# A change to a kernel

A Trainium2 kernel in raw Bass. Each change is traced through the code before it is run; then its result is given, and at the end why.

## The inputs

From the reference program:

~~~python
kernel_name = 'mk_gnn_preln_d4_gnn_r32_c21d67'
~~~

The reference program's inputs, by name, type and shape:

~~~text
x: float32 [3125, 64]
src: int32 [100000]
dst: int32 [100000]
edge_type_200: int32 [100000]
edge_type_8: int32 [100000]
edge_weight: float32 [100000]
L0_gnn_W: float32 [64, 64]
L1_gnn_W_node: float32 [64, 64]
L1_gnn_W_rel: float32 [64, 64]
L1_gnn_attvec: float32 [1, 192]
L1_gnn_rel_emb: float32 [200, 64]
L2_gnn_W: float32 [8, 64, 64]
L3_gnn_Wrel1: float32 [64, 32]
L3_gnn_brel1: float32 [32]
L3_gnn_Wroot1: float32 [64, 32]
L3_gnn_Wrel2: float32 [32, 64]
L3_gnn_brel2: float32 [64]
L3_gnn_Wroot2: float32 [32, 64]
L3_gnn_Wrel3: float32 [64, 64]
L3_gnn_brel3: float32 [64]
L3_gnn_Wroot3: float32 [64, 64]
L3_gnn_Wf1: float32 [129, 32]
L3_gnn_bf1: float32 [32]
L3_gnn_Wr1: float32 [32, 1]
L3_gnn_br1: float32 [1]
L3_gnn_Wf2: float32 [65, 32]
L3_gnn_bf2: float32 [32]
L3_gnn_Wr2: float32 [32, 1]
L3_gnn_br2: float32 [1]
~~~

## The kernel

This version passes the check below. Parts that the changes do not touch are left out, as marked.

~~~python
from contextlib import ExitStack
import concourse.bass as bass
from concourse import mybir
ALU = mybir.AluOpType
ACT = mybir.ActivationFunctionType
AX = mybir.AxisListType
F32 = mybir.dt.float32
F16 = mybir.dt.float16
BF16 = mybir.dt.bfloat16
I32 = mybir.dt.int32
U32 = mybir.dt.uint32
P = 128
N_NODES = 3125
N_EDGES = 100000
D = 64
N_REL = 200
N_TYPE = 8
H1 = 32
EH = 32
CH = -(-N_NODES // P)
NCH = CH + CH % 2
NP_ = NCH * P
FULL = N_NODES // P
TAIL = N_NODES - FULL * P
EP = 125
EC = N_EDGES // EP
HALF = EC // 2
RG = 4
SLOTS = 2 * RG
NB = CH * CH
G = 4
MAX_TILES = (N_EDGES + (P - 1) * NB) // P
# ... lines 33 to 39 stand in the diff
TW = 288
TD = 200
GW = 256
# ... lines 43 to 49 stand in the diff
    with ExitStack() as ctx:
        program(nc, ctx, i, out)
def program(nc, ctx, i, out):
    names = iter(range(10**6))
    def sb(name, shape, dt, at=ctx):
        return at.enter_context(nc.sbuf_tensor(f"{name}_{next(names)}", shape, dt))
    def sem(name):
        return ctx.enter_context(nc.semaphore(f"{name}_{next(names)}"))
    past = sem("past")
    rec = nc.dram_tensor("rec", [P * TILES, REC], F32, kind="Internal").ap()
    rows = nc.dram_tensor("rows", [3, TILES, P], F16, kind="Internal").ap()
    offs_d = nc.dram_tensor("offs_d", [5 * TROWS, P], I32, kind="Internal").ap()
    xw = nc.dram_tensor("xw", [N_TYPE * NP_, D], F32, kind="Internal").ap()
    acc = ctx.enter_context(nc.psum_tensor("acc", [P, 4 * BANK], F32))
    work = ctx.enter_context(nc.psum_tensor("work", [P, 4 * BANK], F32))
    lane = sb("lane", [P, 1], F32)
    lane_hi = sb("lane_hi", [P, 1], F32)
    iota_n = sb("iota_n", [P, P], F32)
    ident = sb("ident", [P, P], F32)
    zeros = sb("zeros", [P, BANK], BF16)
    src_lo = sb("src_lo", [P, TILES], F32)
    dst_lo = sb("dst_lo", [P, TILES], F32)
    weight = sb("weight", [P, TILES], F32)
    typed_src = sb("typed_src", [P, TILES], U32)
    offs = sb("offs", [1, 5, TROWS * P], I32)
    OFF_GS, OFF_GD, OFF_AD, OFF_AS, OFF_RS = range(5)
# ... lines 76 to 79 left out
    def bank_chunks(b):
        lo, hi = b * APB, min((b + 1) * APB, NCH)
        n = hi - lo
        return lo, hi, acc[:, b * BANK:b * BANK + n * AW].rearrange("p (c w) -> p c w", w=AW)
    with ExitStack() as edges:
# ... lines 85 to 89 left out
        before = sb("before", [P, P], BF16, edges)
        notbefore = sb("notbefore", [P, P], BF16, edges)
        counts = [work[:, 2 * half * BANK:2 * (half + 1) * BANK] for half in range(2)]
# ... lines 93 to 96 left out
        with ExitStack() as tmp, nc.Block() as block:
# ... lines 98 to 101 left out
            def _(sp):
                for n, name in enumerate(("src", "dst", "edge_type_200", "edge_type_8")):
                    sp.dma_start(raw[:, n, :], i[name].rearrange("(p c) -> p c", p=EP)).then_inc(s_in, 16)
                sp.dma_start(raw[:, 4, :].bitcast(F32), i["edge_weight"].rearrange("(p c) -> p c", p=EP)).then_inc(s_in, 16)
                sp.wait_ge(s_const, 3)
                sp.dma_start(xs[:, 0:FULL, :], i["x"][0:FULL * P, :].rearrange("(c p) d -> p c d", p=P)).then_inc(s_x, 16)
                sp.dma_start(xs[0:TAIL, FULL, :], i["x"][FULL * P:N_NODES, :]).then_inc(s_x, 16)
                sp.wait_ge(s_const, 5)
# ... lines 110 to 114 left out
                sp.wait_ge(s_pad, 16 * -(-TILES // PADS))
                sp.wait_ge(s_x, 32)
            @block.gpsimd
            def _(gp):
                for m in r_free:
                    gp.sem_inc(m, 1)
                gp.sem_inc(r_read, 2)
                gp.sem_inc(h_used, SLOTS)
# ... lines 123 to 157 left out
        with nc.Block() as block:
            @block.vector
            def _(ve):
                with ve.Fori(0, HALF // RG) as t:
                    for k in range(RG):
                        for half in range(2):
                            ve.wait_ge(h_used, SLOTS * t + 2 * k + half + 1)
                            ve.tensor_scalar(onehot[:, 2 * k + half, :], iota_b[0:EP, :],
                                             bucket[:, bass.ds(RG * t + (half * HALF + k), 1)], None, ALU.is_equal).then_inc(h_made, 1)
# ... lines 167 to 177 left out
        with ExitStack() as tmp:
# ... lines 179 to 196 left out
            with nc.Block() as block:
# ... lines 198 to 204 left out
                def _(ve):
                    n = 0
                    def step(op):
                        nonlocal n
                        op.then_inc(s_v, 1)
                        n += 1
                        ve.wait_ge(s_v, n)
# ... lines 212 to 246 left out
                    ve.sem_inc(s_t, 1)
                    ve.wait_ge(s_t, 2)
                    ve.tensor_copy(fld_t[:, :], work[0:5 * TROWS, 3 * BANK:3 * BANK + P]).then_inc(s_c, 1)
# ... lines 250 to 255 left out
                def _(sp):
                    sp.wait_ge(s_c, 1)
                    sp.dma_start(offs_d, fld_t[:, :]).then_inc(s_o, 16)
                    sp.wait_ge(s_o, 16)
                    sp.dma_start(offs[:, :, :], offs_d.rearrange("(o f t) p -> o f (t p)", o=1, f=5)).then_inc(s_o, 16)
                    sp.wait_ge(s_o, 32)
        with ExitStack() as tmp:
# ... lines 263 to 272 left out
            with nc.Block() as block:
                @block.vector
                def _(ve):
                    def mark(t, n):
                        ve.tensor_scalar(onehot[:, n % SLOTS, :], iota_b[0:EP, :],
                                         bucket[:, bass.ds(2 * RG * t + (n % 2 * HALF + n // 2), 1)], None,
                                         ALU.is_equal).then_inc(r_made, 1)
                    mark(0, 0)
                    mark(0, 1)
                    with ve.Fori(0, EC // CELLS) as t:
                        for n in range(CELLS):
# ... lines 284 to 288 left out
                            ve.tensor_tensor_reduce(junk[:, n % 4, :], onehot[:, k, :], running[k % 2][0:EP, 0:NB], 1.0, 0.0, ALU.mult,
                                                    ALU.add, place[:, g, at:at + 1]).then_inc(r_read, 1)
# ... lines 291 to 301 left out
                            ve.tensor_copy(staged[:, g, :, :].rearrange("p (h c) r -> p h c r", h=2),
                                           halves[:, :, bass.ds(2 * RG * t + RG * g, RG), :]).then_inc(r_staged[g], 1)
                @block.tensor
                def _(pe):
                    def add(which, n):
# ... lines 307 to 316 left out
                    with pe.Fori(0, EC // CELLS) as t:
                        for n in range(CELLS):
# ... lines 319 to 321 left out
                            add(before[0:EP, :], n).then_inc(r_ready, 1)
                @block.gpsimd
                def _(gp):
                    with gp.Fori(0, EC // CELLS) as t:
                        for g in range(2):
                            gp.wait_ge(r_staged[g], t + 1)
                            gp.sem_inc(past, 1)
# ... lines 329 to 332 left out
                def _(ac):
                    with ac.Fori(0, EC // CELLS) as t:
                        for g in range(2):
                            ac.wait_ge(r_sent[g], 16 * SLOTS * t + 16 * SLOTS)
                            ac.sem_inc(r_free[g], 1)
    with ExitStack() as tmp:
# ... lines 339 to 345 left out
        with nc.Block() as block:
            @block.sync
            def _(sp):
                sp.dma_start(allrec[:, :, :], rec.rearrange("(p t) r -> p t r", p=P)).then_inc(s_l, 16)
                for n, (a, b) in enumerate(spans):
                    sp.wait_ge(s_cp[n % 2], n // 2 + 1)
                    sp.dma_start(rows[:, a:b, :].rearrange("f t e -> t f e"),
                                 row_sb[0:b - a, n % 2, :].rearrange("t (f e) -> t f e", f=3)).then_inc(s_wr[n % 2], 16)
                for s in range(2):
                    sp.wait_ge(s_wr[s], 16 * ((len(spans) + 1 - s) // 2))
            @block.tensor
            def _(pe):
                pe.wait_ge(s_l, 16)
                for n, (a, b) in enumerate(spans):
                    pe.wait_ge(s_cp[n % 2], n // 2)
                    for f in range(3):
                        mm = pe.transpose(work[0:b - a, (n % 2) * BANK + f * P:(n % 2) * BANK + (f + 1) * P],
# ... lines 363 to 365 left out
            def _(ac):
                for n, (a, b) in enumerate(spans):
# ... lines 368 to 370 left out
                    ac.copy(row_sb[0:b - a, n % 2, :], work[0:b - a, (n % 2) * BANK:(n % 2) * BANK + 3 * P]).then_inc(s_cp[n % 2], 1)
# ... lines 372 to 378 left out
    edge_a = sb("edge_a", [P, TILES], F32)
    edge_b = sb("edge_b", [P, TILES], F32)
    t_src = sb("t_src", [P, NCH, TW], BF16)
    t_dst = sb("t_dst", [P, NCH, TD], BF16)
    cat = sb("cat", [P, NCH, P], F32)
    cat2 = sb("cat2", [P, NCH, P], F32)
    t_src_f = t_src[:, :, :].rearrange("p c w -> p (c w)")
    t_dst_f = t_dst[:, :, :].rearrange("p c w -> p (c w)")
    cat_f = [c[:, :, :].rearrange("p c w -> p (c w)") for c in (cat, cat2)]
    marks = sb("marks", [P, 2, 4, G * P], BF16)
    bcast = sb("bcast", [P, U, 3, G * P], F16)
    pick = sb("pick", [P, 2, G, P], BF16)
    pick_f = sb("pick_f", [P, 2, G, P], F32)
    near = sb("near", [P, 2, G], F32)
    msg = sb("msg", [P, 2, G, 3 * (D + 1)], BF16)
    msg_f = sb("msg_f", [P, 2, G, D + 1], F32)
    small = sb("small", [P, 2, 4, G], F32)
    wide = sb("wide", [P, 2, BANK], F32)
    iota_bf = sb("iota_bf", [P, P], BF16)
    biases = sb("biases", [P, 8, D], F32)
    w_sb = sb("w_sb", [P, BANK], F32)
    stat = sb("stat", [P, 2, NCH], F32)
    rel_f = sb("rel_f", [P, 2, D + 2], F32)
    rel_t = sb("rel_t", [P, 2, TD], BF16)
    gath = [work[:, 2 * s * BANK:2 * (s + 1) * BANK].rearrange("p (t w) -> p t w", w=GW) for s in range(2)]
    column = {"src": src_lo, "dst": dst_lo}
    acc_off = {"src": OFF_AS, "dst": OFF_AD}
    table_most = {OFF_GS: (CH - 1) * TW, OFF_GD: (CH - 1) * TD}
    ACC_MAX = (CH - 1) * AW + (CH - 1) // APB * (BANK - APB * AW)
    def offsets(eng, field, tile, regs, most):
        eng.load(regs, offs[0:1, field, bass.ds(tile, len(regs))])
        return [eng.snap(r, min_val=0, max_val=most) for r in regs]
    def clear_acc(pe):
        for b in range(4):
            pe.matmul(acc[:, b * BANK:(b + 1) * BANK], zeros[:, 0:P], zeros[:, :], start=True, stop=True)
    m_loaded = [sem(f"m_loaded{u}") for u in range(U)]
    m_marked, m_gathered, m_msg, m_picked, m_added, m_part, m_near, m_kept, m_sum = (
        [sem(f"m_{what}{s}") for s in range(2)]
        for what in ("marked", "gathered", "msg", "picked", "added", "part", "near", "kept", "sum"))
    m_step = sem("m_step")
    first_ones = m_marked + m_gathered + m_msg + m_picked + m_added + m_kept
    pass_sems = first_ones + m_loaded + m_part + m_near + m_sum + [m_step]
# ... lines 421 to 427 stand in the diff
        with nc.Block() as block:
            @block.gpsimd
            def _(gp):
                if counted["pass"]:
                    for m in pass_sems:
                        gp.sem_clear(m)
                for m in first_ones:
                    gp.sem_inc(m, 1)
# ... lines 436 to 484 stand in the diff
                        ve.wait_ge(m_msg[s], k + 1)
# ... lines 486 to 513 stand in the diff
                        ve.wait_ge(m_step, n0 + 2)
# ... lines 515 to 548 stand in the diff
            if kind == "maximum" or mlp is not None:
                @block.gpsimd
                def _(gp):
                    with gp.Fori(0, TURNS) as t:
                        for u in range(U):
                            g, s, k = U * t + u, u % 2, 2 * t + u // 2
                            if kind == "maximum":
                                gp.wait_ge(m_part[s], k + 1)
                                gp.tensor_copy(edge_a[:, bass.ds(G * g, G)], small[:, s, 0, :]).then_inc(m_kept[s], 1)
                            else:
                                gp.wait_ge(m_kept[s], k + 1)
                                gp.tensor_tensor(wide[:, s, 0:G * EH].rearrange("p (t h) -> p t h", h=EH),
                                                 share[:, bass.ds(G * g, G)].unsqueeze(2).to_broadcast([P, G, EH]),
                                                 mlp[0].unsqueeze(1).to_broadcast([P, G, EH]), ALU.mult).then_inc(m_part[s], 1)
            @block.scalar
            def _(ac):
                with ac.Fori(0, TURNS) as t:
                    for u in range(U):
                        g, s, k = U * t + u, u % 2, 2 * t + u // 2
                        if kind == "plain":
                            ac.wait_ge(m_gathered[s], k + 2)
                            ac.wait_ge(m_added[s], k + 1)
# ... lines 571 to 577 stand in the diff
                                factor = small[:, s, 1, :]
                                ac.activation(factor, small[:, s, 0, :], ACT.Exp).then_inc(m_near[s], 1)
                            else:
                                factor = near[:, s, :]
                                ac.copy(factor, share[:, bass.ds(G * g, G)]).then_inc(m_near[s], 1)
                            ac.wait_ge(m_near[s], k + 1)
                            ac.wait_ge(m_sum[s], k + 1)
                            ac.wait_ge(m_added[s], k + 1)
                            for j in range(G):
                                op = ac.activation(msg_f[:, s, j, 0:width], row_sums[s][:, j, :], ACT.Copy,
                                                   scale=factor[:, j:j + 1])
                            op.then_inc(m_msg[s], 1)
            @block.tensor
            def _(pe):
                regs = {f: [pe.alloc_register(f"{name}_{f}_{j}") for j in range(2 * G)] for f in kinds + [acc_off[into]]}
# ... lines 593 to 600 stand in the diff
                                rhs = table[:, first:first + n]
                            else:
                                most = TW if field == OFF_GS else TD
                                rhs = table[:, bass.ds(at[field][j], most)][:, first:first + n]
                            mm = pe.matmul(gath[s][:, j, col:col + n], marks[:, s, mark_n, j * P:(j + 1) * P], rhs,
                                           start=start, stop=stop)
                    mm.then_inc(m_gathered[s], 1)
                def add(at, s, k):
                    if kind == "maximum":
                        return
                    pe.wait_ge(m_msg[s], k + 2)
                    pe.wait_ge(m_picked[s], k + 2)
                    for j in range(G):
                        sums = acc[:, bass.ds(at[j], width)]
                        if kind == "plain":
                            for r in range(3):
                                mm = pe.matmul(sums, pick[:, s, j, :], msg[:, s, j, r * width:(r + 1) * width],
                                               start=False, stop=False, skip_group_check=True)
                        else:
                            mm = pe.matmul(sums, pick_f[:, s, j, :], msg_f[:, s, j, 0:width], start=False, stop=False,
                                           skip_group_check=True)
                    mm.then_inc(m_added[s], 1)
                if kind != "maximum":
                    clear_acc(pe)
                gather({f: offsets(pe, f, 0, regs[f][0:G], table_most[f]) for f in kinds}, 0, 0)
                with pe.Fori(0, TURNS) as t:
                    for h in range(U // 2):
                        first, k = G * (U * t + 2 * h), 2 * t + h
                        here = {f: offsets(pe, f, first + G, regs[f], table_most[f]) for f in kinds}
                        to = [0] * 2 * G
                        if kind != "maximum":
                            to = offsets(pe, acc_off[into], first, regs[acc_off[into]], ACC_MAX)
                        gather({f: here[f][0:G] for f in kinds}, 1, k)
                        add(to[0:G], 0, k)
                        gather({f: here[f][G:2 * G] for f in kinds}, 0, k + 1)
                        add(to[G:2 * G], 1, k)
# ... lines 637 to 642 left out
    with nc.Block() as block:
        @block.gpsimd
        def _(gp):
            for m in l_tp + l_in + l_xt + l_mm + l_out + l_back:
                gp.sem_inc(m, 1)
            gp.memset(edge_a[:, :], 0.0)
            gp.memset(edge_b[:, :], 0.0)
            gp.memset(cat[:, :, :], 0.0)
            gp.memset(cat2[:, :, :], 0.0)
            gp.memset(t_src[:, :, :], 0.0)
            gp.memset(t_dst[:, :, :], 0.0)
    def linear(name, x, k_dim, m, finish, store=None, chunks=NCH):
# ... lines 655 to 657 left out
        if store is not None:
# ... lines 659 to 661 left out
        with nc.Block() as block:
            @block.scalar
            def _(ac):
                with ac.Fori(0, chunks // 2) as t:
                    for s in range(2):
                        ac.wait_ge(l_tp[s], t + c0)
                        ac.copy(xt[:, s, 0, 0:k_dim], x(2 * t + s)).then_inc(l_in[s], 1)
                    for s in range(2):
                        ac.wait_ge(l_tp[s], t + c0 + 1)
                        ac.wait_ge(l_mm[s], t + c0)
                        ac.copy(xt[0:k_dim, s, 1, :], turned[s][0:k_dim, :]).then_inc(l_xt[s], 1)
            @block.tensor
            def _(pe):
                with pe.Fori(0, chunks // 2) as t:
# ... lines 676 to 679 left out
                    for s in range(2):
                        pe.wait_ge(l_xt[s], t + c0 + 1)
                        pe.wait_ge(l_out[s], t + c0)
                        pe.matmul(product[s], xt[0:k_dim, s, 1, :], w_sb[0:k_dim, 0:m], start=True, stop=True).then_inc(l_mm[s], 1)
# ... lines 684 to 691 left out
            if store is not None:
                @block.sync
                def _(sp):
                    with sp.Fori(0, chunks // 2) as t:
                        for s in range(2):
                            sp.wait_ge(l_out[s], t + c0 + 1)
                            store(sp, 2 * t + s, s).then_inc(l_sent[s], 16)
                        for s in range(2):
                            sp.wait_ge(l_sent[s], 16 * (t + sent0 + 1))
                            sp.sem_inc(l_back[s], 1)
# ... lines 702 to 705 left out
    def stepper(ve):
        def step(op):
            op.then_inc(s_ve, 1)
            counted["ve"] += 1
            ve.wait_ge(s_ve, counted["ve"])
        return step
    def split(ve, step, x, hi, mid, lo, rest):
        step(ve.tensor_copy(hi, x))
        step(ve.tensor_tensor(rest, x, hi, ALU.subtract))
        step(ve.tensor_copy(mid, rest))
        step(ve.tensor_tensor(lo, rest, mid, ALU.subtract))
# ... lines 717 to 739 left out
    def weights(loads):
        counted["load"] += 16 * len(loads)
        with nc.Block() as block:
            @block.sync
            def _(sp):
                for dest, what in loads:
                    sp.dma_start(dest, what).then_inc(s_ld, 16)
                sp.wait_ge(s_ld, counted["load"])
# ... lines 748 to 750 left out
    with nc.Block() as block:
        @block.vector
        def _(ve):
# ... lines 754 to 756 left out
            split(ve, step, hs[:, :, :], t_src[:, :, 0:D], t_src[:, :, W0:W0 + D], t_src[:, :, 2 * W0:2 * W0 + D], cat[:, :, 0:D])
            step(ve.tensor_copy(iota_bf[:, :], iota_n[:, :]))
    edge_pass("l0", [(0, False)], "dst", W0, [(0, OFF_GS, t_src_f, 0, 3 * W0, 0, True, True)], "plain")
    weights([(w_sb[0:D, 0:D], i["L0_gnn_W"])])
    counted["ac"] += 1
    with nc.Block() as block:
        @block.vector
        def _(ve):
            step = stepper(ve)
            for b in banks:
                lo, hi, a = bank_chunks(b)
                step(ve.tensor_tensor(hs[:, lo:hi, :], hs[:, lo:hi, :], a[:, :, 0:D], ALU.add))
# ... lines 769 to 771 left out
            step(ve.reciprocal(deg[:, :], stat[:, 0, :]))
        @block.scalar
        def _(ac):
            ac.wait_ge(s_ve, counted["sqrt"])
            ac.activation(stat[:, 0, :], deg[:, :], ACT.Sqrt).then_inc(s_ac, 1)
    linear("lin0", lambda c: chunk(hs, c, D), D, D,
           lambda ve, c, s, y: ve.tensor_scalar(chunk(cat, c, D), y, deg[:, bass.ds(c, 1)], None, ALU.mult))
    with nc.Block() as block:
        @block.scalar
        def _(ac):
            ac.activation(hs[:, :, :], cat[:, :, 0:D], ACT.Tanh)
    layernorm(lambda ve, step: step(ve.tensor_tensor(xs[:, :, :], xs[:, :, :], hs[:, :, :], ALU.add)))
    with nc.Block() as block:
        @block.vector
        def _(ve):
            ve.memset(cat2[:, 0:2, 0:D], 0.0)
    weights([(w_sb[0:D, 0:D], i["W_node_T"]), (w_sb[0:D, D:2 * D], i["W_rel_T"]),
             (cat2[:, 0, 0:D], i["L1_gnn_rel_emb"][0:P, :]), (cat2[0:N_REL - P, 1, 0:D], i["L1_gnn_rel_emb"][P:N_REL, :])]
            + [(biases[:, j, :], i["L1_gnn_attvec"][0:1, j * D:(j + 1) * D].to_broadcast([P, D])) for j in range(3)])
    linear("lin1", lambda c: chunk(hs, c, D), D, D, lambda ve, c, s, y: ve.tensor_copy(chunk(cat, c, D), y))
    with nc.Block() as block:
        @block.vector
        def _(ve):
            ve.tensor_copy(w_sb[0:D, 0:D], w_sb[0:D, D:2 * D])
    linear("linr", lambda c: chunk(cat2, c, D), D, D, lambda ve, c, s, y: ve.tensor_copy(chunk(rel_f, c, D), y), chunks=2)
    SP3 = 3 * W0
    with nc.Block() as block:
        @block.vector
        def _(ve):
            step = stepper(ve)
            tmp, tmp2 = cat2[:, :, 0:D], cat2[:, :, D:2 * D]
            step(ve.memset(t_dst[:, :, :], 0.0))
            step(ve.memset(t_dst[:, :, D:W0], 1.0))
            step(ve.memset(rel_t[:, :, :], 0.0))
            split(ve, step, cat[:, :, 0:D], t_dst[:, :, 0:D], t_dst[:, :, W0:W0 + D], t_dst[:, :, 2 * W0:2 * W0 + D], tmp)
            split(ve, step, rel_f[:, :, 0:D], rel_t[:, :, 0:D], rel_t[:, :, W0:W0 + D], rel_t[:, :, 2 * W0:2 * W0 + D], tmp[:, 0:2, :])
            for j, (rows_in, n, table, first) in enumerate(((cat, NCH, t_src, 0), (cat, NCH, t_dst, SP3), (rel_f, 2, rel_t, SP3))):
                step(ve.tensor_tensor(tmp[:, 0:n, :], rows_in[:, 0:n, 0:D], biases[:, j, :].unsqueeze(1).to_broadcast([P, n, D]), ALU.mult))
                step(ve.tensor_reduce(stat[:, 0, 0:n], tmp[:, 0:n, :], AX.X, ALU.add))
                split(ve, step, stat[:, 0, 0:n], table[:, 0:n, first], table[:, 0:n, first + 1], table[:, 0:n, first + 2], stat[:, 1, 0:n])
    rel_tf = flat(rel_t[:, :, :])
    edge_pass("l1max", [(0, False), (1, False), (2, False), (2, True)], "src", 0, [
        (0, OFF_GS, t_src_f, 0, 3, 0, True, False), (1, OFF_GD, t_dst_f, SP3, 3, 0, False, False),
        (2, None, rel_tf, SP3, 3, 0, False, False), (3, None, rel_tf, TD + SP3, 3, 0, False, True)], "maximum")
# ... lines 816 to 822 stand in the diff
                gp.sem_inc(m, 1)
    with nc.Block() as block:
        @block.scalar
        def _(ac):
            with ac.Fori(0, NCH // 2) as t:
                for s in range(2):
                    ac.wait_ge(x_tp[s], t + 1)
                    ac.copy(xt[:, s, 0, :], chunk(cat, 2 * t + s, P)).then_inc(x_in[s], 1)
        @block.tensor
        def _(pe):
            with pe.Fori(0, NCH // 2) as t:
                for s in range(2):
                    pe.wait_ge(x_in[s], t + 1)
                    pe.wait_ge(x_out[s], t + 1)
                    pe.transpose(work[:, s * BANK:s * BANK + P], xt[:, s, 0, :], ident[:, :]).then_inc(x_tp[s], 1)
        @block.vector
        def _(ve):
# ... lines 840 to 850 stand in the diff
        (0, OFF_GS, t_src_f, 0, 3, SP3, True, True)], "softmax")
    with nc.Block() as block:
        @block.vector
        def _(ve):
            step = stepper(ve)
            for b in banks:
                lo, hi, a = bank_chunks(b)
                step(ve.tensor_copy(hs[:, lo:hi, :], a[:, :, 0:D]))
                step(ve.tensor_scalar(deg[:, lo:hi], a[:, :, D], 1e-12, None, ALU.add))
            step(ve.reciprocal(deg[:, :], deg[:, :]))
            step(ve.tensor_tensor(hs[:, :, :], hs[:, :, :], deg[:, :].unsqueeze(2).to_broadcast([P, NCH, D]), ALU.mult))
    layernorm(lambda ve, step: step(ve.tensor_tensor(xs[:, :, :], xs[:, :, :], hs[:, :, :], ALU.add)))
    weights([(w_sb[0:D, :].rearrange("i (r h) -> i r h", r=N_TYPE), i["L2_gnn_W"].rearrange("r i h -> i r h"))])
    xw_rows = xw.rearrange("(r n) d -> n r d", r=N_TYPE)
    linear("lin2", lambda c: chunk(hs, c, D), D, N_TYPE * D, lambda ve, c, s, y: ve.tensor_copy(wide[:, s, :], y),
           store=lambda sp, c, s: sp.dma_start(xw_rows[bass.ds(P * c, P), :, :], wide[:, s, :].rearrange("p (r d) -> p r d", r=N_TYPE)))
    ty_idx = sb("ty_idx", [P, 2, G], U32)
    ty_msg = sb("ty_msg", [P, 2, G, D], F32)
    ty_chosen, ty_rows, ty_picked, ty_added = ([sem(f"ty_{what}{s}") for s in range(2)]
                                               for what in ("chosen", "rows", "picked", "added"))
    with nc.Block() as block:
        @block.gpsimd
        def _(gp):
            for m in ty_added:
                gp.sem_inc(m, 1)
    with nc.Block() as block:
        @block.vector
        def _(ve):
            with ve.Fori(0, GROUPS // 2) as t:
                for s in range(2):
                    g = 2 * t + s
                    ve.wait_ge(ty_added[s], t + 1)
                    ve.tensor_tensor(pick_f[:, s, :, :], iota_n[:, :].unsqueeze(1).to_broadcast([P, G, P]),
                                     dst_lo[:, bass.ds(G * g, G)].unsqueeze(2).to_broadcast([P, G, P]),
                                     ALU.is_equal).then_inc(ty_picked[s], 1)
        @block.scalar
        def _(ac):
            with ac.Fori(0, GROUPS // 2) as t:
                for s in range(2):
                    ac.wait_ge(ty_added[s], t + 1)
                    ac.copy(ty_idx[:, s, :], typed_src[:, bass.ds(G * (2 * t + s), G)]).then_inc(ty_chosen[s], 1)
        @block.gpsimd
        def _(gp):
            with gp.Fori(0, GROUPS // 2) as t:
                for s in range(2):
                    gp.wait_ge(ty_chosen[s], t + 1)
                    gp.sem_inc(past, 1)
                    for j in range(G):
                        gp.indirect_dma_start(out=ty_msg[:, s, j, :], out_offset=None, in_=xw,
                                              in_offset=bass.IndirectOffsetOnAxis(ap=ty_idx[:, s, j:j + 1], axis=0)).then_inc(ty_rows[s], 16)
        @block.tensor
        def _(pe):
            regs = [pe.alloc_register(f"ty_r{j}") for j in range(G)]
            clear_acc(pe)
            with pe.Fori(0, GROUPS // 2) as t:
                for s in range(2):
# ... lines 907 to 909 left out
                    for j in range(G):
                        mm = pe.matmul(acc[:, bass.ds(at[j], D)], pick_f[:, s, j, :], ty_msg[:, s, j, :], start=False, stop=False,
# ... lines 912 to 915 left out
    def add_sums(ve, step):
        for b in banks:
            lo, hi, a = bank_chunks(b)
            step(ve.tensor_tensor(xs[:, lo:hi, :], xs[:, lo:hi, :], a[:, :, 0:D], ALU.add))
    layernorm(add_sums)
    def conv_loads(n, k_dim, m):
        return [(w_sb[0:k_dim, 0:m], i[f"L3_gnn_Wrel{n}"]), (w_sb[k_dim:2 * k_dim, 0:m], i[f"L3_gnn_Wroot{n}"]),
                (biases[:, 0, 0:m], i[f"L3_gnn_brel{n}"].rearrange("(o m) -> o m", o=1).to_broadcast([P, m]))]
    def mlp_loads(n, k_dim):
        wf = i[f"L3_gnn_Wf{n}"]
        return [(w_sb[0:k_dim, 0:EH], wf[0:k_dim, :]), (w_sb[0:k_dim, EH:2 * EH], wf[k_dim:2 * k_dim, :]),
                (biases[:, 1, 0:EH], i[f"L3_gnn_bf{n}"].rearrange("(o m) -> o m", o=1).to_broadcast([P, EH])),
                (biases[:, 2, 0:EH], wf[2 * k_dim:2 * k_dim + 1, :].to_broadcast([P, EH])),
                (biases[:, 3, 0:EH], i[f"L3_gnn_Wr{n}"].rearrange("h o -> o h").to_broadcast([P, EH])),
                (biases[:, 3, EH:EH + 1], i[f"L3_gnn_br{n}"].rearrange("(o m) -> o m", o=1).to_broadcast([P, 1]))]
    def conv_tables(n, k_dim, net):
        if net:
            weights(mlp_loads(n, k_dim))
            linear(f"mlp{n}", lambda c: chunk(hs, c, k_dim), k_dim, 2 * EH,
                   lambda ve, c, s, y: ve.tensor_copy(chunk(cat, c, 2 * EH), y))
        with nc.Block() as block:
            @block.vector
            def _(ve):
                step = stepper(ve)
                rest = cat2[:, :, 0:k_dim]
                split(ve, step, hs[:, :, 0:k_dim], *(t_src[:, :, q * k_dim:(q + 1) * k_dim] for q in range(3)), rest)
                if net:
                    k3 = 3 * k_dim
                    rest = cat2[:, :, 0:EH]
                    split(ve, step, cat[:, :, 0:EH], *(t_src[:, :, k3 + q * EH:k3 + (q + 1) * EH] for q in range(3)), rest)
                    step(ve.tensor_tensor(cat[:, :, EH:2 * EH], cat[:, :, EH:2 * EH],
                                          biases[:, 1, 0:EH].unsqueeze(1).to_broadcast([P, NCH, EH]), ALU.add))
                    split(ve, step, cat[:, :, EH:2 * EH], *(t_dst[:, :, q * EH:(q + 1) * EH] for q in range(3)), rest)
    def conv(n, k_dim, m):
        weights(conv_loads(n, k_dim, m))
        with nc.Block() as block:
            @block.vector
            def _(ve):
                step = stepper(ve)
                for b in banks:
                    lo, hi, a = bank_chunks(b)
                    step(ve.tensor_copy(cat[:, lo:hi, 0:k_dim], a[:, :, 0:k_dim]))
                step(ve.tensor_copy(cat[:, :, k_dim:2 * k_dim], hs[:, :, 0:k_dim]))
        linear(f"conv{n}", lambda c: chunk(cat, c, 2 * k_dim), 2 * k_dim, m,
               lambda ve, c, s, y: ve.tensor_tensor(chunk(hs, c, m), y, biases[:, 0, 0:m], ALU.add))
        with nc.Block() as block:
            @block.vector
            def _(ve):
                ve.tensor_scalar(hs[:, :, 0:m], hs[:, :, 0:m], 0.0, None, ALU.max)
# ... lines 965 to 973 stand in the diff
    edge_pass("l3_3", [(0, False)], "dst", D, [(0, OFF_GS, t_src_f, 0, 3 * D, 0, True, True)], "weighted", share=edge_b)
    conv(3, D, D)
    with nc.Block() as block:
        @block.vector
        def _(ve):
            ve.tensor_tensor(xs[:, :, :], xs[:, :, :], hs[:, :, :], ALU.add)
    s_out = sem("s_out")
    with nc.Block() as block:
        @block.sync
        def _(sp):
            sp.dma_start(out[0:FULL * P, :].rearrange("(c p) d -> p c d", p=P), xs[:, 0:FULL, :]).then_inc(s_out, 16)
            sp.dma_start(out[FULL * P:N_NODES, :], xs[0:TAIL, FULL, :]).then_inc(s_out, 16)
            sp.wait_ge(s_out, 32)
def kernel(**inputs):
    import numpy as np
    import concourse.bacc as bacc
    from concourse import mybir
    from concourse.bass_utils import run_bass_kernel_spmd
    host = {name: np.ascontiguousarray(a) for name, a in inputs.items()}
    host["W_node_T"] = np.ascontiguousarray(host.pop("L1_gnn_W_node").T)
    host["W_rel_T"] = np.ascontiguousarray(host.pop("L1_gnn_W_rel").T)
    nc = bacc.Bacc("TRN2", target_bir_lowering=False, num_devices=1)
    arrays, aps = {}, {}
    for name, a in host.items():
        arrays[f"in_{name}"] = a
        aps[name] = nc.dram_tensor(f"in_{name}", a.shape, mybir.dt.from_np(a.dtype), kind="ExternalInput").ap()
    out = nc.dram_tensor("out", (N_NODES, D), mybir.dt.float32, kind="ExternalOutput").ap()
    build(nc, aps, out)
    return run_bass_kernel_spmd(nc, [arrays], core_ids=[0]).results[0]["out"]
~~~

## The check

Each version is built for the chip and then run in the instruction-level simulator with its race detector on. The run must end, and the outputs must be finite and agree with the reference within bounds. A version can fail by a data race, a semaphore race, a deadlock, NaN or inf, wrong values, a read of memory that it has not written, or a refusal by the build. The simulator fills memory that was never written with NaN and refuses most reads of bytes that still belong to an earlier tile.

## Change 1, to the kernel above

~~~diff
--- before.py
+++ after.py
@@ -33,7 +33,7 @@
 U = 4
 TURNS = -(-MAX_TILES // (U * G))
 GROUPS = U * TURNS
-TILES = (GROUPS + 1) * G
+TILES = (GROUPS + 2) * G
 TROWS = -(-TILES // P)
 PADS = 192
 REC = 8
@@ -43,7 +43,7 @@
 AW = 72
 BANK = 512
 APB = BANK // AW
-NEG = -1.0e30
+FAR = 2.0 ** 100
 EPS = 1e-5
 assert EP * EC == N_EDGES and EC % (4 * RG) == 0 and EP <= P
 def build(nc, i, out):
@@ -421,7 +421,10 @@
     x_in, x_tp, x_out = ([sem(f"x_{what}{s}") for s in range(2)] for what in ("in", "tp", "out"))
     counted = {"pass": 0, "linear": 0, "sent": 0, "load": 0, "ve": 0, "ac": 0}
     def edge_pass(name, fields, into, width, gathers, kind, share=None, mlp=None):
-        need_rows = sorted({f[0] for f in fields})
+        n_rows = 1 + max(f for f, _ in fields)
+        high_too = fields[-1][1]
+        assert fields == [(f, False) for f in range(n_rows)] + [(n_rows - 1, True)] * high_too
+        n_hid = 3 if 3 * (width + EH) <= GW else 2
         row_sums = [wide[:, s, BANK // 2:BANK].rearrange("p (t w) -> p t w", w=D)[:, :, 0:width] if width <= D
                     else wide[:, s, 0:G * width].rearrange("p (t w) -> p t w", w=width) for s in range(2)]
         kinds = sorted({gt[1] for gt in gathers if gt[1] is not None})
@@ -436,49 +439,73 @@
             if kind == "maximum":
                 @block.vector
                 def _(ve):
-                    ve.memset(cat[:, :, :], NEG)
-                    ve.memset(cat2[:, :, :], NEG)
+                    ve.memset(cat[:, :, :], FAR)
+                    ve.memset(cat2[:, :, :], FAR)
         counted["pass"] += 1
         with nc.Block() as block:
             @block.sync
             def _(sp):
                 def load(t, u):
-                    for f in need_rows:
-                        sp.dma_start(bcast[:, u, f, :], rows[f, bass.ds(G * (U * t + u), G), :].rearrange("(o t) e -> o (t e)", o=1)
-                                     .to_broadcast([P, G * P])).then_inc(m_loaded[u], 16)
+                    sp.dma_start(bcast[:, u, 0:n_rows, :],
+                                 rows[0:n_rows, bass.ds(G * (U * t + u), G), :].rearrange("(o f) t e -> o f (t e)", o=1)
+                                 .to_broadcast([P, n_rows, G * P])).then_inc(m_loaded[u], 16)
                 for u in range(U):
                     load(0, u)
                 with sp.Fori(1, TURNS) as t:
                     for u in range(U):
                         sp.wait_ge(m_marked[u % 2], 2 * t + u // 2)
                         load(t, u)
-                sp.wait_ge(m_marked[0], 2 * TURNS)
-                load(TURNS, 0)
+                for u in range(2):
+                    sp.wait_ge(m_marked[u], 2 * TURNS)
+                    load(TURNS, u)
             @block.vector
             def _(ve):
-                def mark(u, s, t, k):
-                    ve.wait_ge(m_loaded[u], 16 * len(need_rows) * (t + 1))
-                    ve.wait_ge(m_gathered[s], k + 1)
-                    for n, (f, high) in enumerate(fields):
-                        op = ve.tensor_scalar(marks[:, s, n, :], bcast[:, u, f, :], (lane_hi if high else lane)[:, 0:1], None,
+                def mark(t, u):
+                    if isinstance(t, int):
+                        u = u + U * t
+                        t, k = u // U, u // 2
+                    else:
+                        t, k = t + u // U, 2 * t + u // 2
+                    ve.wait_ge(m_loaded[u % U], 16 * t + 16)
+                    ve.wait_ge(m_gathered[u % 2], k + 1)
+                    op = ve.tensor_scalar(marks[:, u % 2, 0:n_rows, :], bcast[:, u % U, 0:n_rows, :], lane[:, 0:1], None, ALU.is_equal)
+                    if high_too:
+                        op = ve.tensor_scalar(marks[:, u % 2, n_rows, :], bcast[:, u % U, n_rows - 1, :], lane_hi[:, 0:1], None,
                                               ALU.is_equal)
-                    op.then_inc(m_marked[s], 1)
+                    op.then_inc(m_marked[u % 2], 1)
                 def choose(g, s, k):
-                    if kind == "maximum":
-                        ve.wait_ge(m_near[s], k + 1)
-                        for j in range(G):
-                            op = ve.tensor_scalar(pick[:, s, j, :], iota_bf[:, :], near[:, s, j:j + 1], NEG, ALU.not_equal, ALU.mult)
-                    else:
-                        ve.wait_ge(m_added[s], k + 1)
-                        op = ve.tensor_tensor((pick if kind == "plain" else pick_f)[:, s, :, :],
-                                              iota_n[:, :].unsqueeze(1).to_broadcast([P, G, P]),
-                                              column[into][:, bass.ds(G * g, G)].unsqueeze(2).to_broadcast([P, G, P]), ALU.is_equal)
-                    op.then_inc(m_picked[s], 1)
+                    ve.wait_ge(m_added[s], k + 1)
+                    ve.tensor_tensor((pick if kind == "plain" else pick_f)[:, s, :, :],
+                                     iota_n[:, :].unsqueeze(1).to_broadcast([P, G, P]),
+                                     column[into][:, bass.ds(G * g, G)].unsqueeze(2).to_broadcast([P, G, P]),
+                                     ALU.is_equal).then_inc(m_picked[s], 1)
                 def sum_parts(s):
                     return ve.tensor_reduce(row_sums[s], gath[s][:, :, 0:3 * width].rearrange("p t (q w) -> p t w q", q=3),
                                             AX.X, ALU.add)
-                def message(g, s, k):
+                def network_step(g, s, k, n):
+                    hid = wide[:, s, 0:G * EH].rearrange("p (t h) -> p t h", h=EH)
+                    add = wide[:, s, G * EH:2 * G * EH].rearrange("p (t h) -> p t h", h=EH)
+                    w_out, b_out, dest = mlp[1:]
+                    if n == 0:
+                        ve.wait_ge(m_sum[s], k + 1)
+                        ve.wait_ge(m_part[s], k + 1)
+                        op = ve.tensor_tensor(hid, hid, add, ALU.add)
+                    else:
+                        ve.wait_ge(m_step, 4 * g + n)
+                        if n == 1:
+                            op = ve.scalar_tensor_tensor(out=hid, in0=hid, scalar=0.0, in1=w_out.unsqueeze(1).to_broadcast([P, G, EH]),
+                                                         op0=ALU.max, op1=ALU.mult)
+                        elif n == 2:
+                            op = ve.tensor_reduce(small[:, s, 0, :], hid, AX.X, ALU.add)
+                        else:
+                            ve.sem_inc(m_kept[s], 1)
+                            op = ve.tensor_scalar(dest[:, bass.ds(G * g, G)], small[:, s, 0, :], b_out, None, ALU.add)
+                    op.then_inc(m_step, 1)
+                def group(t, u):
+                    g, s, k = U * t + u, u % 2, 2 * t + u // 2
                     if kind == "plain":
+                        choose(g, s, k)
+                        mark(t, u + 2)
                         return
                     ve.wait_ge(m_gathered[s], k + 2)
                     if kind == "weighted":
@@ -486,28 +513,29 @@
                         op = sum_parts(s)
                         if mlp is None:
                             op.then_inc(m_sum[s], 1)
+                            mark(t, u + 2)
+                            choose(g, s, k)
                             return
-                        w_row, w_out, b_out, dest = mlp
-                        n0 = 4 * g
-                        hid = wide[:, s, 0:G * EH].rearrange("p (t h) -> p t h", h=EH)
-                        add = wide[:, s, G * EH:2 * G * EH].rearrange("p (t h) -> p t h", h=EH)
-                        ve.tensor_reduce(add, gath[s][:, :, 3 * width:3 * width + 2 * EH].rearrange("p t (q h) -> p t h q", q=2),
+                        if u > 0:
+                            network_step(g - 1, 1 - s, 2 * t + (u - 1) // 2, 1)
+                        ve.tensor_reduce(wide[:, s, G * EH:2 * G * EH].rearrange("p (t h) -> p t h", h=EH),
+                                         gath[s][:, :, 3 * width:3 * width + n_hid * EH].rearrange("p t (q h) -> p t h q", q=n_hid),
                                          AX.X, ALU.add).then_inc(m_sum[s], 1)
-                        ve.wait_ge(m_sum[s], k + 1)
-                        ve.wait_ge(m_part[s], k + 1)
-                        ve.tensor_tensor(hid, hid, add, ALU.add).then_inc(m_step, 1)
-                        ve.wait_ge(m_step, n0 + 1)
-                        ve.scalar_tensor_tensor(out=hid, in0=hid, scalar=0.0, in1=w_out.unsqueeze(1).to_broadcast([P, G, EH]),
-                                                op0=ALU.max, op1=ALU.mult).then_inc(m_step, 1)
-                        ve.wait_ge(m_step, n0 + 2)
-                        ve.tensor_reduce(small[:, s, 0, :], hid, AX.X, ALU.add).then_inc(m_step, 1)
-                        ve.wait_ge(m_step, n0 + 3)
-                        ve.tensor_scalar(dest[:, bass.ds(G * g, G)], small[:, s, 0, :], b_out, None, ALU.add).then_inc(m_step, 1)
-                        ve.sem_inc(m_kept[s], 1)
+                        if u > 0:
+                            network_step(g - 1, 1 - s, 2 * t + (u - 1) // 2, 2)
+                        mark(t, u + 2)
+                        if u > 0:
+                            network_step(g - 1, 1 - s, 2 * t + (u - 1) // 2, 3)
+                        choose(g, s, k)
+                        network_step(g, s, k, 0)
+                        if u == U - 1:
+                            for n in range(1, 4):
+                                network_step(g, s, k, n)
                     elif kind == "maximum":
-                        n0 = (G + 2) * g
+                        n0 = (G + 1) * g
                         ve.wait_ge(m_kept[s], k + 1)
                         ve.tensor_reduce(small[:, s, 1, :], gath[s][:, :, 0:3], AX.X, ALU.add).then_inc(m_step, 1)
+                        mark(t, u + 2)
                         ve.wait_ge(m_step, n0 + 1)
                         ve.scalar_tensor_tensor(out=small[:, s, 0, :], in0=small[:, s, 1, :], scalar=0.2,
                                                 in1=small[:, s, 1, :], op0=ALU.mult, op1=ALU.max).then_inc(m_step, 1)
@@ -515,34 +543,33 @@
                         ve.sem_inc(m_part[s], 1)
                         ve.wait_ge(m_picked[s], k + 2)
                         for j in range(G):
-                            ve.wait_ge(m_step, n0 + 1 + j)
+                            if j >= 2:
+                                ve.wait_ge(m_step, n0 + 1 + j)
+                            elif j == 0:
+                                ve.wait_ge(m_msg[1 - s], k + 1 + s)
                             top = cat_f[j % 2][:, bass.ds(top_at[G * s + j], P)]
                             op = ve.scalar_tensor_tensor(out=top, in0=pick[:, s, j, :], scalar=small[:, s, 0, j:j + 1], in1=top,
-                                                         op0=ALU.add, op1=ALU.max)
-                            op.then_inc(m_step, 1)
-                        ve.sem_inc(m_msg[s], 1)
-                    elif kind == "softmax":
+                                                         op0=ALU.subtract, op1=ALU.min)
+                            op.then_inc(m_step if j < G - 1 else m_msg[s], 1)
+                    else:
                         ve.wait_ge(m_msg[s], k + 1)
-                        n0 = 2 * g
                         ve.tensor_reduce(small[:, s, 2, :], gath[s][:, :, 3 * width:3 * width + 3], AX.X, ALU.add).then_inc(m_step, 1)
-                        ve.wait_ge(m_step, n0 + 1)
+                        mark(t, u + 2)
+                        ve.wait_ge(m_step, 2 * g + 1)
                         ve.tensor_tensor(small[:, s, 0, :], edge_a[:, bass.ds(G * g, G)], small[:, s, 2, :],
                                          ALU.subtract).then_inc(m_part[s], 1)
                         sum_parts(s).then_inc(m_sum[s], 1)
                         ve.sem_inc(m_step, 1)
+                        choose(g, s, k)
                 if kind == "maximum":
                     max_regs = [ve.alloc_register(f"{name}_off{j}") for j in range(2 * G)]
-                mark(0, 0, 0, 0)
+                mark(0, 0)
+                mark(0, 1)
                 with ve.Fori(0, TURNS) as t:
                     for u in range(U):
                         if kind == "maximum" and u % 2 == 0:
                             top_at = offsets(ve, OFF_RS, G * (U * t + u), max_regs, (CH - 1) * P)
-                        if u + 1 < U:
-                            mark(u + 1, (u + 1) % 2, t, 2 * t + (u + 1) // 2)
-                        else:
-                            mark(0, 0, t + 1, 2 * t + 2)
-                        choose(U * t + u, u % 2, 2 * t + u // 2)
-                        message(U * t + u, u % 2, 2 * t + u // 2)
+                        group(t, u)
                 if kind == "maximum":
                     for r in max_regs:
                         ve.free_register(r)
@@ -571,7 +598,11 @@
                             ac.copy(msg[:, s, :, 0:3 * width], gath[s][:, :, 0:3 * width]).then_inc(m_msg[s], 1)
                         elif kind == "maximum":
                             ac.wait_ge(m_msg[s], k + 1)
-                            ac.copy(near[:, s, :], column[into][:, bass.ds(G * g, G)]).then_inc(m_near[s], 1)
+                            ac.activation(near[:, s, :], column[into][:, bass.ds(G * g, G)], ACT.Copy, scale=-FAR).then_inc(m_near[s], 1)
+                            ac.wait_ge(m_near[s], k + 1)
+                            for j in range(G):
+                                op = ac.activation(pick[:, s, j, :], iota_n[:, :], ACT.Abs, bias=near[:, s, j:j + 1], scale=FAR)
+                            op.then_inc(m_picked[s], 1)
                         else:
                             if kind == "softmax":
                                 ac.wait_ge(m_part[s], k + 1)
@@ -593,8 +624,6 @@
                 def gather(at, s, k):
                     pe.wait_ge(m_marked[s], k + 2)
                     pe.wait_ge(m_msg[s], k + 1)
-                    if mlp is not None:
-                        pe.wait_ge(m_kept[s], k + 1)
                     for j in range(G):
                         for mark_n, field, table, first, n, col, start, stop in gathers:
                             if field is None:
@@ -816,7 +845,7 @@
     with nc.Block() as block:
         @block.vector
         def _(ve):
-            ve.tensor_tensor(cat[:, :, :], cat[:, :, :], cat2[:, :, :], ALU.max)
+            ve.tensor_tensor(cat[:, :, :], cat[:, :, :], cat2[:, :, :], ALU.min)
         @block.gpsimd
         def _(gp):
             for m in x_tp + x_out:
@@ -840,11 +869,13 @@
             with ve.Fori(0, NCH // 2) as t:
                 for s in range(2):
                     ve.wait_ge(x_tp[s], t + 2)
-                    ve.tensor_reduce(stat[:, 0, bass.ds(2 * t + s, 1)], work[:, s * BANK:s * BANK + P], AX.X, ALU.max).then_inc(x_out[s], 1)
+                    ve.tensor_reduce(stat[:, 0, bass.ds(2 * t + s, 1)], work[:, s * BANK:s * BANK + P], AX.X, ALU.min).then_inc(x_out[s], 1)
     with nc.Block() as block:
         @block.vector
         def _(ve):
-            split(ve, stepper(ve), stat[:, 0, :], t_src[:, :, 0], t_src[:, :, 1], t_src[:, :, 2], stat[:, 1, :])
+            step = stepper(ve)
+            step(ve.tensor_scalar(stat[:, 0, :], stat[:, 0, :], -1.0, None, ALU.mult))
+            split(ve, step, stat[:, 0, :], t_src[:, :, 0], t_src[:, :, 1], t_src[:, :, 2], stat[:, 1, :])
     edge_pass("l1sum", [(0, False), (1, False), (2, False), (2, True)], "src", W0, [
         (1, OFF_GD, t_dst_f, 0, 3 * W0, 0, True, False),
         (2, None, rel_tf, 0, 3 * W0, 0, False, False), (3, None, rel_tf, TD, 3 * W0, 0, False, True),
@@ -965,9 +996,12 @@
     for n, k_dim, m, w, dest in ((1, D, H1, weight, edge_a), (2, H1, D, edge_a, edge_b)):
         conv_tables(n, k_dim, True)
         k3 = 3 * k_dim
-        edge_pass(f"l3_{n}", [(0, False), (1, False)], "dst", k_dim, [
-            (0, OFF_GS, t_src_f, 0, k3 + 2 * EH, 0, True, False), (0, OFF_GS, t_src_f, k3 + 2 * EH, EH, k3 + EH, False, False),
-            (1, OFF_GD, t_dst_f, 0, 2 * EH, k3, False, False), (1, OFF_GD, t_dst_f, 2 * EH, EH, k3 + EH, False, True)],
+        if k3 + 3 * EH <= GW:
+            gathers = [(0, OFF_GS, t_src_f, 0, k3 + 3 * EH, 0, True, False), (1, OFF_GD, t_dst_f, 0, 3 * EH, k3, False, True)]
+        else:
+            gathers = [(0, OFF_GS, t_src_f, 0, k3 + 2 * EH, 0, True, False), (0, OFF_GS, t_src_f, k3 + 2 * EH, EH, k3 + EH, False, False),
+                       (1, OFF_GD, t_dst_f, 0, 2 * EH, k3, False, False), (1, OFF_GD, t_dst_f, 2 * EH, EH, k3 + EH, False, True)]
+        edge_pass(f"l3_{n}", [(0, False), (1, False)], "dst", k_dim, gathers,
             "weighted", share=w, mlp=(biases[:, 2, 0:EH], biases[:, 3, 0:EH], biases[:, 3, EH:EH + 1], dest))
         conv(n, k_dim, m)
     conv_tables(3, D, False)
~~~

### Trace

1. The hunks in order.
   - `TILES` becomes `(GROUPS + 2) * G`, which sizes `rec`, `rows`, `src_lo` and similar tensors.
   - `NEG` gives way to `FAR = 2.0 ** 100`.
   - `need_rows` becomes `n_rows`/`high_too`/`n_hid`.
   - `cat` and `cat2` are filled with `FAR`. One DMA loads all rows of `bcast` slot u (`m_loaded[u]` +16), and two tail loads replace one.
   - `mark` runs two groups ahead and covers all rows in one op. `choose` loses its maximum branch. `network_step` spreads the four network ops (`m_step`, `m_kept`, `wide`, `small`).
   - `group` replaces `message`. The maximum branch uses subtract/min and 5 `m_step` per group.
   - ScalarE now writes `near` and `pick` for maximum and increments `m_picked`.
   - `gather` drops its `m_kept` wait.
   - The final combines use min, then a multiply by -1. The `l3_2` gathers become two matmuls.

2. Sizes. MAX_TILES = (100000 + 127*625)//128 = 1401, TURNS = 88, GROUPS = 352, TILES = 1416 (was 1412), TROWS = 12 both before and after. The pad count ceil(1416/192) = 8 is also unchanged. The last load starts at tile 4*(352+1) = 1412 and ends at 1416, inside `rows`. The furthest PE offset read ends at tile 1400+12 = 1412. SBUF growth is about 16 bytes per column array, too little to call for a sum. The filling of `rec` and the definition of `spans` are left out, so they are not judged.

3. The load. `rows[0:n_rows, ds, :]` becomes `o f (t e)`; t and e have steps 128 and 1 and merge to 512. It broadcasts to [P, n_rows, 512], matching `bcast[:, u, 0:n_rows, :]`. Each slot u has one load in flight and its own semaphore, as the Trainium skill's DMA page asks: only the full 16 means landed. Is a slot overwritten early? Group (t-1,u) is mark number 2(t-1)+u//2 of its parity, and `m_marked` starts at 1, so after that mark it is 2t+u//2, exactly the load's wait. For the tail, u=0 and 1 wait for 176, which is the mark of groups 348 and 349. That holds.

4. Lookahead of `mark`. Preamble: groups 0 and 1 wait for `m_loaded` 16 and `m_gathered` 1, the seeded value. At t=0, u=3: u+2=5 gives slot 1, t'=1, k=2; waits are `m_loaded[1]` >= 32 and `m_gathered[1]` >= 3, meaning seed plus groups 1 and 3. Group 3's gather precedes VectorE's processing of the group in every kind but plain, where `mark` itself waits for that gather. At t=87, u=3: slot 1, `m_loaded[1]` >= 16*89 = 1424, which is 89 loads including the tail. Marks of 352 and 353 both complete, so no DMA is left unwaited. With `high_too`, the increment sits on the second op of VectorE's FIFO, and plane `n_rows` is distinct from 0:n_rows. For l1max that is planes 0..2 plus 3, within 4. The assert holds for all printed field lists.

5. Does the plain kind deadlock? Group g: `choose` waits `m_added[s]` >= k+1, the add of g-2. PE issues add(g-2) before gather(g), and that add's message and pick came earlier. Then `mark` waits for gather g, whose mark was made in group g-2. ScalarE waits for gather g and add g-2. No cycle appears. Weighted without a network and softmax follow the same order; softmax adds two to `m_step` per group, and its wait 2g+1 matches. `row_sums[s]` is rewritten only after `m_msg[s]` >= k+1, so the earlier ScalarE read has ended.

6. Network steps. Group 0: sums, hidden reduce (`m_sum` 1), mark 2, choose, n=0 waits `m_sum` 1 and `m_part` 1, `m_step` becomes 1. Group 1: n=1 of group 0 waits 1, giving 2; n=2 waits 2, giving 3; n=3 waits 3, increments `m_kept[0]` to 2, giving 4; n=0 of group 1 gives 5. Group 2 waits 4*1+1 = 5. At u=3 the remaining three run in place, so each trip ends at a multiple of 16. GPSIMD's group 2 waits `m_kept[0]` >= 2, satisfied when n=2's read of `hid` is finished, so its overwrite is ordered. `add` at 128:256 is rewritten two groups later, behind waits on `m_step` beyond its n=0 read. `row_sums` occupies 256:512, disjoint.

7. The removed `m_kept` wait. What did it protect? `gath[s]` is read by `sum_parts` and the hidden reduce; the latter increments `m_sum`. ScalarE waits `m_sum[s]` >= k+1 before `m_msg`, and gather waits `m_msg[s]` >= k+1. Thus the PSUM reads are finished without `m_kept`. The two `gath` slots span different bank pairs, so reads of one while PE fills the other do not collide.

8. Gather shapes. l3_1: 192+96 = 288 > 256, the old form, `n_hid` 2. l3_2: 96+96 = 192, `n_hid` 3; the second matmul puts 96 columns at 96, all inside the first's 0:192, where the start matmul has set the bits, so they add. Table layout k3+q*EH and q*EH gives three equal parts, matching the q=3 reduce.

9. Maximum, values. `near` = -FAR*lo; `pick` = |FAR*iota + near|. FAR is a power of two, so a match gives exactly 0 and a mismatch at least 2^100 (up to about 2^107 for lanes below 128), finite in bf16 and fp32. `pick - score` is -score on a match and about FAR otherwise; min against FAR keeps minus the largest score. The later min, transpose, min and -1 restore the maximum; the operand order subtracts the score from `pick`. A node without edges holds -FAR, finite, and contributes 0 through a zero mark. Pointer bias with immediate scale is a legal ScalarE form.

10. Maximum, ordering. ScalarE waits `m_msg[s]` >= k+1, so the VectorE readers of `pick[s]` from g-2 are complete; it waits `m_near` k+1 between writing and reading `near`. VectorE waits `m_picked` k+2. `m_step` per group: reduce, leaky op, j=0,1,2, totalling 5 = G+1. For g=1: reduce gives 6, leaky 7, j=0 gives 8, j=1 gives 9; j=2 waits 8, j=3 waits 9, so same-buffer updates are ordered. Does j=1 follow the previous j=3 on `cat2`? The j=0 wait on `m_msg[1-s]`: g=1 (s=1,k=0) needs `m_msg[0]` >= 2, group 0's last update; g=2 (s=0,k=1) needs `m_msg[1]` >= 2, group 1's. The previous j=2 is covered by the wait n0+1. `small[:, s, 0]` is rewritten behind `m_kept`, which GPSIMD raises after its copy.

11. Weighing. No printed line shows a fault. The riskiest new access is the `cat2` read-modify-write of j=1 across groups, closed by `ve.wait_ge(m_msg[1 - s], k + 1 + s)`; next is the dropped `m_kept` wait, closed by `m_sum` before `m_msg`. Residual doubt is in the left-out preparation lines that depend on `TILES`. The forecast is a pass.

Verdict before the run: it passes the check (chance of passing: 84 in 100).

### Result

The version passed the check.

## Why change 1 passed

A near version failed with a data race:

~~~text
RaceCondition: Single-core race (core 0)
WRITE(wide_96) without proper synchronization with prior op READ(wide_96) which is DVE instruction #10029, but this WRITE is only synchronized with DVE instructions through #10027.
Prior Instruction I-5075 : DVE TensorReduce wait:S[m_step_125]>=R[DVE_tmp_5072] out=[dt.float32@small_95_set:[[32, 128], [1, 4]]] in=[dt.float32@wide_96_set:[[1024, 128], [32, 4], [1, 32]]] op=AluOpType.add axis=AxisListType.X  update:S[m_step_125]++1
[cut]
~~~

From that version to this one:

~~~diff
--- before.py
+++ after.py
@@ -499,8 +499,7 @@
                             op = ve.tensor_reduce(small[:, s, 0, :], hid, AX.X, ALU.add)
                         else:
+                            ve.sem_inc(m_kept[s], 1)
                             op = ve.tensor_scalar(dest[:, bass.ds(G * g, G)], small[:, s, 0, :], b_out, None, ALU.add)
                     op.then_inc(m_step, 1)
-                    if n == 2:
-                        ve.sem_inc(m_kept[s], 1)
                 def group(t, u):
                     g, s, k = U * t + u, u % 2, 2 * t + u // 2
~~~

The network's second reduce reads `hid`, the first 128 columns of `wide[:, s]`, while GPSIMD will overwrite those columns for the group two later as soon as `m_kept[s]` allows. This is the place where the near version broke.

In this version `ve.sem_inc(m_kept[s], 1)` stands in the last branch, behind `ve.wait_ge(m_step, 4 * g + n)` with n = 3. That value needs the increment which the reduce posts on completion, so the read has ended.

The near version put the `sem_inc` right after the reduce was issued. The Trainium skill's PSUM page states the rule: a sequencer-only instruction waits for earlier ones to be dispatched, not completed.

The message fits. The prior read is a `TensorReduce` over `[[1024, 128], [32, 4], [1, 32]]` of `wide_96`, into `small_95_set`, updating `m_step_125`: the n = 2 step, DVE #10029. The write is covered only through #10027, likely the n = 1 step that the reduce's own wait proves finished. The cut message does not name the writer; it is likely GPSIMD's `tensor_tensor` into `wide`. The kernel before the change was protected by `ve.wait_ge(m_step, n0 + 3)`, ahead of its `sem_inc`.

On a chip. No chip run of this version is shown, and a pass in the simulator leaves that open.

The trace in hindsight. The forecast was right. Step 6 decided it: "n=3 waits 3, increments `m_kept[0]` to 2", and GPSIMD's group 2 waits for 2, so its overwrite follows the finished read. One sentence of step 5 is false, without effect on the verdict: weighted without a network and softmax do not follow the plain order, since they call `mark(t, u + 2)` before `choose(g, s, k)`, and plain calls `choose` first; no cycle arises, because both wait for gather g before either call. Recounted and agreeing: TILES 1416, loads ending at 1416, `m_loaded[1]` 1424, 16 `m_step` per trip with the network, 5 per maximum group. Step 11 named the `cat2` update as riskiest, whereas the near version broke at the handoff that step 6 had closed. Steps 2 and 11 left the preparation that depends on `TILES` open because its lines are left out; the pass settles that for the checker only.

To carry over. When network steps are spread over later groups, check that a standalone `sem_inc` which frees a buffer stands behind a wait that proves the last reader complete, or an explicit drain, not merely after that reader's issue.
